# A change to a kernel

A Trainium2 kernel in raw Bass. Each change is traced through the code before it is run; then its result is given, and at the end why.

## The inputs

From the reference program:

~~~python
kernel_name = 'mk_adaln_d2_jaxref_r8_111f4b'
~~~

The reference program's inputs, by name, type and shape:

~~~text
L0_attn_x: float32 [8, 512, 128]
L0_attn_w_qkv: float32 [128, 384]
L0_attn_b_qkv: float32 [384]
L0_attn_w_proj: float32 [128, 128]
L0_attn_b_proj: float32 [128]
L0_ffn_W1: float32 [8, 256, 128]
L0_ffn_b1: float32 [8, 256]
L0_ffn_W2: float32 [8, 128, 256]
L0_ffn_b2: float32 [8, 128]
L0_ffn_Wg: float32 [8, 128]
L0_ffn_bg: float32 [8]
L0_c: float32 [8, 128]
L0_wmod: float32 [128, 768]
L1_attn_Wq: float32 [128, 768]
L1_attn_Wk: float32 [128, 768]
L1_attn_Wv: float32 [128, 1536]
L1_attn_Wg: float32 [128, 1536]
L1_attn_Wo: float32 [1536, 128]
L1_attn_conv_q: float32 [768, 4]
L1_attn_conv_k: float32 [768, 4]
L1_attn_conv_v: float32 [1536, 4]
L1_attn_Wgk: float32 [128, 12]
L1_attn_Wb: float32 [128, 12]
L1_attn_b_b: float32 [12]
L1_attn_A_log: float32 [12]
L1_attn_dt_bias: float32 [12]
L1_attn_g_norm_weight: float32 [128]
L1_ffn_router_w: float32 [128, 8]
L1_ffn_w1: float32 [128, 512]
L1_ffn_b1: float32 [512]
L1_ffn_w2: float32 [512, 128]
L1_ffn_b2: float32 [128]
L1_c: float32 [8, 128]
L1_wmod: float32 [128, 768]
~~~

## The kernel

This version passes the check below. Parts that the changes do not touch are left out, as marked.

~~~python
from contextlib import ExitStack
import concourse.bass as bass
from concourse import mybir
F32 = mybir.dt.float32
BF16 = mybir.dt.bfloat16
U32 = mybir.dt.uint32
ALU = mybir.AluOpType
ACT = mybir.ActivationFunctionType
AX = mybir.AxisListType
P = 128
MASKED = -1.0e30
ENTER, LEAVE = (0, 3), 4
# ... lines 13 to 19 stand in the diff
    "top_d": 1, "top_e": 1, "comb_ready": 1, "ct_ps": 1, "ct_sb": 1, "b2_ps": 1, "hid_ps": 16, "hid_sb": 16,
    "moe_ps": 8, "moe_acc": 8, "gb_ps": 1, "gb_z": 1, "gb_e": 1, "gk_ready": 1, "z_ps": 24, "tap0": 24, "taps": 24, "taps_added": 24,
# ... lines 22 to 31 stand in the diff
    return b * IN_ROW[signal.name] + ahead * IN_ROW[signal.name] + k
def wide(ap, shape):
    return ap.unsqueeze(len(ap.shape)).to_broadcast(shape)
def adaln_two_layers(nc, L0_attn_x, L0_attn_w_qkv, L0_attn_b_qkv, L0_attn_w_proj, L0_attn_b_proj, L0_ffn_W1, L0_ffn_b1,
# ... lines 36 to 39 left out
    NB, T, D = L0_attn_x.shape
    NT = T // P
# ... lines 42 to 47 left out
    HD, DK, DV = 12, 64, 128
    NP = HD // 2
    NG, GH = 3, 4
    NL, LH = 2, 6
    L_16, L_SB, L_PS = 3 * NL, 5 * NL, 8 * NL
    HS = [slice(0, 8, 2), slice(1, 8, 2), slice(8, 12)]
    BEFORE = [2, 2, 3]
    BY_ROWS = [(1, 0), (0, 0), (2, 1), (0, 1), (2, 3), (0, 2), (1, 1), (0, 3), (1, 2), (2, 0), (1, 3), (2, 2)]
    FIRST, LAST = (1, 0, 2), (7, 10, 11)
    UPPER_DONE, LOWER_FROM = 4, 9
    NQK, NCV = 2 * NP, 2 * NP + HD
# ... lines 59 to 61 left out
    with ExitStack() as ctx:
        def sb(name, shape, dt=F32):
            return ctx.enter_context(nc.sbuf_tensor(name, shape, dt))
        def dram(name, shape, dt=F32):
            return nc.dram_tensor(name, shape, dt).ap()
        banks = ctx.enter_context(nc.psum_tensor("bank", [P, 8 * 512], F32))
        PS = [banks[:, 512 * i:512 * (i + 1)] for i in range(8)]
        def sig(name):
            return ctx.enter_context(nc.semaphore(name))
# ... lines 71 to 93 left out
        conv = sb("conv", [P, NCV, 4])
# ... lines 95 to 120 left out
        qk_t = vq[:, 0:NQK * T].rearrange("p (n t) -> p n t", t=T)
# ... lines 122 to 128 left out
        HW = HD * P
        arena = sb("arena", [P, 14 * HW])
# ... lines 131 to 137 left out
        dec_a, bm_a, ub_a, t_a, x_a, rb_a, qse_a, dl_a, ob_a = [carve(HW) for _ in range(9)]
        ktok, sd_a = carve(HW // 2), carve(HW // 2)
        kd = kd_a.rearrange("p (i h d) -> p i h d", i=2, h=HD)
        pt = pt_a.rearrange("p (i h w) -> p i h w", i=2, h=HD)
# ... lines 142 to 145 left out
        rb, qse, dl, ob = heads(rb_a), heads(qse_a), heads(dl_a), heads(ob_a)
# ... lines 147 to 153 stand in the diff
        u32 = sb("u32", [P, HD, 32])
        u64 = sb("u64", [P, HD, DK])
        bm2 = sb("bm2", [P, HD, P])
        def gate(c):
            return ogt if c + 1 < NT else bm2
# ... lines 159 to 164 left out
        beta = sb("beta", [P, NT, HD])
        dec = sb("dec", [P, NT, 2, HD])
        neg_dec = sb("neg_dec", [P, NT, HD])
        dec_end = sb("dec_end", [P, NT, NP])
        ssq = sb("ssq", [P, NT, 2 * HD])
        rn = sb("rn", [P, NT, 2 * HD])
        fac = sb("fac", [P, 3, HD])
# ... lines 172 to 209 left out
        first_in, consts_in, masks_made, spare_made, spare_rows, silu_c, prologue_ps, gates_made, weights_turned, rows_out, weights_out = [
            ctx.enter_context(nc.semaphore(n)) for n in
# ... lines 212 to 218 left out
        ln_var, ln_rstd, ln_xn, ln_ps, h_ready = [sig(n) for n in ("ln_var", "ln_rstd", "ln_xn", "ln_ps", "h_ready")]
        dve_step, act_step = sig("dve_step"), sig("act_step")
        qk_ps, qk_f, qk_parts, rest_made, v_ps, v_ready = [sig(n) for n in (
            "qk_ps", "qk_f", "qk_parts", "rest_made", "v_ps", "v_ready")]
# ... lines 223 to 232 left out
        z_ps, tap0, taps, taps_added, qkv_t, vt_ps, v_tok = [sig(n) for n in (
            "z_ps", "tap0", "taps", "taps_added", "qkv_t", "vt_ps", "v_tok")]
        gm_ready, small_ps, kt_ps, qt_ps, dec_ready, k_sq, q_sq = [sig(n) for n in (
            "gm_ready", "small_ps", "kt_ps", "qt_ps", "dec_ready", "k_sq", "q_sq")]
        k_ss, q_ss, k_norm, q_norm, beta_ready, v_scaled, kd_ready = [sig(n) for n in (
            "k_ss", "q_ss", "k_norm", "q_norm", "beta_ready", "v_scaled", "kd_ready")]
# ... lines 239 to 244 stand in the diff
            "ks_ps", "r_ready", "qs_ps", "qse_ready", "yd_ps", "dl_ready", "pd_ps", "o_ready", "su_ps", "sd_ready", "s_ready")]
        gt_ps, gate_ready, osq_ready, ot_ready, of_ready, on_ready, og_ready, og_ps, ogt_ready, wo_ps, wo_done = [
            sig(n) for n in ("gt_ps", "gate_ready", "osq_ready", "ot_ready", "of_ready", "on_ready", "og_ready", "og_ps",
# ... lines 248 to 256 left out
        UNITS = [(t, range(hs.start + HG * i, hs.stop + HG * i)) for i in range(2) for t, hs in HALF]
# ... lines 258 to 274 left out
        def z_bank(n):
            return PS[2 + n % 3]
        def vt_bank(i):
# ... lines 278 to 284 stand in the diff
            return few_banks if c < 2 else PS[2:5]
        def g_banks(c):
            return few_banks if c < 2 else PS[0:3]
        def qk2_banks(c):
            return few_banks if c < 2 else PS[3:6]
        low_banks, high_banks, ks_banks, su_banks = PS[0:3], PS[3:6], PS[5:8], PS[6:8]
# ... lines 291 to 293 left out
        def gate_banks(c):
            return [[PS[7], PS[6], PS[2]], [PS[7], PS[2], PS[6]], [PS[2], PS[7], PS[6]], [PS[3], PS[6], PS[7]]][c]
        def level_bank(s, g):
            return PS[s % 2 * 4 + g]
# ... lines 298 to 332 stand in the diff
        act_stops = [NQK + 1, NQK + 5, NQK + 9, NCV]
# ... lines 334 to 337 left out
            return [range(a, z) for a, z in zip([0] + stops, stops)]
# ... lines 339 to 364 stand in the diff
            (w1[:, :], L1_ffn_w1), (w2[:, :, :], L1_ffn_w2.rearrange("(j p) n -> p j n", p=P)),
# ... lines 366 to 402 left out
        def _(pe):
# ... lines 404 to 466 left out
            with pe.Fori(0, NB) as b:
# ... lines 468 to 474 left out
                def lower():
                    lowers[0] += 1
                    return at(b, lower_ps, lowers[0])
# ... lines 478 to 650 left out
                def to_rows(c, first, done, banks):
                    for i, lot in enumerate((range(0, 4), range(4, NP))):
# ... lines 653 to 656 left out
                        last.then_inc(done, 1)
                def keys(c):
                    if c == 0:
# ... lines 660 to 671 stand in the diff
                    if c == 1:
                        pe.wait_ge(pt_ready, at(b, pt_ready, NG))
                        keep_warm(5, 22)
                    to_rows(c, 0, qt_ps, q_banks(c))
                def mask(c):
                    pe.wait_ge(gm_ready, at(b, gm_ready, c + 1))
                    for g in range(NG):
                        if c == 0 and g == 0:
# ... lines 680 to 685 stand in the diff
                def key_row(g, j):
                    h = range(HD)[HS[g]][j]
                    return h, slice(DK * (h % 2), DK * (h % 2) + DK)
                def key_products(c, banks, with_first, done, ready):
                    sl = slice(c * P, (c + 1) * P)
# ... lines 691 to 712 left out
                def attend(c):
                    def multiplied(g):
                        if c < 2:
                            pe.wait_ge(gd_ready, at(b, gd_ready, NG * c + g + 1))
                    key_products(c, qk2_banks(c), 0, qk2_ps, multiplied)
# ... lines 718 to 724 stand in the diff
                        pe.wait_ge(gd_ready, at(b, gd_ready, NG * (c + 2)))
                        pe.wait_ge(pt_ready, at(b, pt_ready, NG * (c + 2)))
# ... lines 727 to 779 left out
                def gate_proj(c):
# ... lines 781 to 790 left out
                    else:
                        pe.wait_ge(gate_ready, at(b, gate_ready, NG * c))
                        gate_group(c, 1)
# ... lines 794 to 836 stand in the diff
                            pe.wait_ge(dl_ready, at(b, dl_ready, NG * c + (2 if i == 0 else 3)))
                            ps = su_banks[i]
                            for n in lot:
                                for s in range(2):
# ... lines 841 to 846 stand in the diff
                        pe.wait_ge(qse_ready, at(b, qse_ready, NG * c + g + 1))
                        ps = low_banks[g]
                        for j, h in enumerate(range(HD)[HS[g]]):
                            last = mm(ps[:, j * P:(j + 1) * P], pt[:, c % 2, h, :], dl[:, h, :], start=True, stop=True)
                        last.then_inc(pd_ps, 1)
                def turn_out(c):
                    if c + 1 == NT:
                        keep_warm(7, 4)
                    if c + 1 < NT:
# ... lines 856 to 862 stand in the diff
                        for j in range(GH):
                            last = tr(ps[:, j * P:(j + 1) * P], og[:, GH * g + j, :], ident[:, :])
                        last.then_inc(og_ps, 1)
                def project(c):
# ... lines 867 to 870 left out
                    pe.wait_ge(ogt_ready, at(b, ogt_ready, NG * (c + 1)))
                    for h in range(HD):
                        last = mm(ps[:, 0:D], ogt[:, h, :], wo[:, h, :], start=(h == 0), stop=(h == HD - 1))
# ... lines 874 to 880 stand in the diff
                        walk[name](c)
# ... lines 882 to 904 left out
        def _(dve):
# ... lines 906 to 940 left out
            def step():
                steps[0] += 1
                return at(row[0], dve_step, steps[0])
# ... lines 944 to 1002 left out
            with dve.Fori(0, NB) as b:
# ... lines 1004 to 1103 left out
                def convolve(i):
                    for n in lots(tap_stops)[i]:
                        dve.wait_ge(tap0, at(b, tap0, n + 1))
                        ps, a = z_bank(n), acc[:, n % 4, :]
                        for k in (2, 3):
                            ins = V.scalar_tensor_tensor(a[:, k:T], ps[:, 0:T - k], conv[:, n, 3 - k:4 - k], a[:, k:T], ALU.mult, ALU.add)
                            if k < 3:
                                ins.then_inc(dve_step, 1)
                                dve.wait_ge(dve_step, step())
# ... lines 1113 to 1133 stand in the diff
                        V.tensor_tensor(bms[c % 2][:, hs, :], g_banks(c)[g][:, :].rearrange("p (h t) -> p h t", h=GH), dt[:, hs, :], ALU.mult).then_inc(gd_ready, 1)
                def attend(c):
                    for g, hs in enumerate(HS):
                        dve.wait_ge(qk2_ps, at(b, qk2_ps, NG * c + g + 1))
                        V.tensor_tensor(pt[:, c % 2, hs, :], qk2_banks(c)[g][:, :].rearrange("p (h t) -> p h t", h=GH), dt[:, hs, :], ALU.mult).then_inc(pt_ready, 1)
                def subst(c):
# ... lines 1140 to 1153 left out
                def levels(c):
                    dve.wait_ge(t_in, at(b, t_in, 16 * 16 * (c + 1)))
                    for s in range(3):
                        for g in range(NL):
# ... lines 1158 to 1160 left out
                            if s == 0:
                                if c == 0 and g == 0:
                                    dve.wait_ge(z_ps, at(b, z_ps, NCV))
                                ins = V.tensor_tensor(ub[:, hs, :], ps, mask16d[:, :].unsqueeze(1).to_broadcast([P, LH, DK]), ALU.mult)
                            elif s == 1:
# ... lines 1166 to 1169 left out
                                V.tensor_tensor(xw[0:DK, hs, 0:DK], x16[0:DK, hs, :], ps[0:DK], ALU.subtract)
                                ins = V.tensor_tensor(xw[DK:P, hs, DK:P], x16[DK:P, hs, :], ps[DK:P], ALU.subtract)
# ... lines 1172 to 1178 stand in the diff
                        ps = ks_banks[g]
# ... lines 1180 to 1185 stand in the diff
                            dve.wait_ge(su_ps, at(b, su_ps, 2 * c + i + 1))
                            if i == 0:
                                dve.wait_ge(qs_ps, at(b, qs_ps, NG * (c + 1)))
                            ns = slice(4 * i, min(4 * i + 4, NP))
                            n = ns.stop - ns.start
                            V.tensor_tensor(state[:, ns, :], su_banks[i][:, 0:n * DV].rearrange("p (n v) -> p n v", n=n), sdec[:, ns, :], ALU.add).then_inc(s_ready, 1)
                    for g, hs in enumerate(HS):
                        dve.wait_ge(pd_ps, at(b, pd_ps, NG * c + g + 1))
                        dve.wait_ge(qse_ready, at(b, qse_ready, NG * c + g + 1))
                        if c and g == 0:
                            dve.wait_ge(og_ready, at(b, og_ready, c))
                        V.tensor_tensor(ob[:, hs, :], low_banks[g][:, :].rearrange("p (h t) -> p h t", h=GH), qse[:, hs, :], ALU.add).then_inc(o_ready, 1)
                def rms(c):
                    dve.wait_ge(osq_ready, at(b, osq_ready, c + 1))
                    V.reduce_sum(fac[:, 0, :], osq, AX.X).then_inc(dve_step, 1)
# ... lines 1201 to 1209 left out
                def square(c):
# ... lines 1211 to 1216 left out
                def scale(c):
                    dve.wait_ge(of_ready, at(b, of_ready, c + 1))
# ... lines 1219 to 1225 stand in the diff
                            hs = slice(GH * g, GH * (g + 1))
                            V.tensor_tensor(og[:, hs, :], og[:, hs, :], wide(fac[:, 1, hs], [P, GH, DV]), ALU.mult).then_inc(on_ready, 1)
                def project(c):
# ... lines 1229 to 1231 left out
                    dve.wait_ge(wo_ps, at(b, wo_ps, c + 1))
                    V.tensor_tensor(wide_x(c), wo_bank(c)[:, 0:D], gates[:, 2, :], ALU.mult).then_inc(dve_step, 1)
                    dve.wait_ge(dve_step, step())
# ... lines 1235 to 1241 stand in the diff
                    walk[stage.__name__] = lambda ahead, stage=stage: stage(b, ahead)
                for name, c in dve_stages:
# ... lines 1244 to 1293 left out
        def _(act):
            A = nc.scalar
# ... lines 1296 to 1307 left out
            def step():
                steps[0] += 1
                return at(row[0], act_step, steps[0])
# ... lines 1311 to 1329 left out
            with act.Fori(0, NB) as b:
# ... lines 1331 to 1409 left out
                def values(i):
                    for n in range(LAST_V, NCV) if i else ():
                        copy_v(n - NQK)
                def keys(c):
                    if c:
                        act.wait_ge(kd_ready, at(b, kd_ready, c))
                    for i, n in enumerate((512, 256)):
# ... lines 1417 to 1427 stand in the diff
                    act.wait_ge(act_step, step())
                    A.activation(rn[:, c, HD:2 * HD], ssq[:, c, HD:2 * HD], ACT.Exp, scale=0.5).then_inc(act_step, 1)
                    act.wait_ge(act_step, step())
                    A.activation(ssq[:, c, HD:2 * HD], ssq[:, c, HD:2 * HD], ACT.Exp, scale=-1.0).then_inc(k_norm, 1)
                def query_scale(c):
# ... lines 1433 to 1442 left out
                def levels(c):
                    lower = [(slice(32, 64), slice(0, 32)), (slice(96, P), slice(64, 96))]
                    for s in range(3, 8):
                        for g in range(NL):
# ... lines 1447 to 1458 left out
                            elif s == 6:
                                ins = A.copy(u64[DK:P, hs, :], ps[DK:P])
                            else:
                                ins = A.mul(xw[0:DK, hs, DK:P], ps[0:DK], -1.0)
                            ins.then_inc(lv_sb, 1)
                def gate_silu(c):
                    nc.scalar.preload_act_table_set("silu_and_others")
                    for g in range(NG):
                        act.wait_ge(gt_ps, at(b, gt_ps, NG * c + g + 1))
                        if c == 2 and g == 0:
# ... lines 1469 to 1487 stand in the diff
                        A.activation(osq[:, hs, :], ob[:, hs, :], ACT.Square).then_inc(osq_ready, 1)
                def rms(c):
# ... lines 1490 to 1493 left out
                def project(c):
                    act.wait_ge(o_ready, at(b, o_ready, NG * (c + 1)))
                    for g in range(NG):
# ... lines 1497 to 1503 stand in the diff
                        walk[name](c)
# ... lines 1505 to 1514 left out
        def _(pool):
# ... lines 1516 to 1580 left out
            with pool.Fori(0, NB) as b:
# ... lines 1582 to 1587 left out
                def convolve(i):
# ... lines 1589 to 1591 left out
                def mask(c):
                    if c == 0:
                        pool.wait_ge(gk_ready, at(b, gk_ready, 1))
# ... lines 1595 to 1602 stand in the diff
                        G.tensor_tensor(bms[c % 2][:, hs, :], bms[c % 2][:, hs, :], wide(beta[:, c, hs], [P, GH, P]), ALU.mult).then_inc(bm_ready, 1)
                    pool.wait_ge(dec_ready, at(b, dec_ready, 1))
                    pool.wait_ge(k_sq, at(b, k_sq, 2 * (c + 1)))
# ... lines 1606 to 1612 stand in the diff
                def levels(c):
                    if c == 0:
                        pool.wait_ge(qkv_t, at(b, qkv_t, NCV))
# ... lines 1616 to 1625 stand in the diff
                    pool.wait_ge(yd_ps, at(b, yd_ps, NG * (c + 1)))
# ... lines 1627 to 1645 stand in the diff
                    if name in walk and (name, c) != ("rms", NT - 1):
                        walk[name](c)
        @block.sync
        def _(sp):
# ... lines 1650 to 1687 left out
            with sp.Fori(0, NB) as b:
# ... lines 1689 to 1698 left out
                sp.dma_start(wconv[:, 2 * nq:2 * nq + nv], L1_attn_Wv).then_inc(wc_in, 16)
# ... lines 1700 to 1706 stand in the diff
                    sp.wait_ge(b_out, at(b, b_out, 16 * NBK * (c + 1)))
                    sp.dma_start(blk[:, :], b_bounce.rearrange("q h j i -> (q h) (j i)")).then_inc(b_in, 16)
# ... lines 1709 to 1725 left out
def kernel(**inputs):
# ... lines 1727 to 1732 left out
    for name in _INS:
        a = _np.ascontiguousarray(inputs[name])
        arrays[f"in_{name}_dram"] = a
        args.append(nc.dram_tensor(f"in_{name}_dram", a.shape, _mybir.dt.from_np(a.dtype), kind="ExternalInput").ap())
    shape, dtype = _OUT
    args.append(nc.dram_tensor("out_dram", shape, _mybir.dt.from_np(_np.dtype(dtype)), kind="ExternalOutput").ap())
# ... lines 1739 to 1741 left out
~~~

## The check

Each version is built for the chip and then run in the instruction-level simulator with its race detector on. The run must end, and the outputs must be finite and agree with the reference within bounds. A version can fail by a data race, a semaphore race, a deadlock, NaN or inf, wrong values, a read of memory that it has not written, or a refusal by the build. The simulator fills memory that was never written with NaN and refuses most reads of bytes that still belong to an earlier tile. The race detector takes semaphore waits and drains, with what follows from them, as order. Queue order serves between TensorE's matmuls and transposes, except in the row-tile case below; on another engine it does not order a compute instruction's write after an earlier compute instruction's read, whatever the distance. It also counts as data races, when nothing orders them, two engines on one PSUM bank and 32-partition quadrant, reads included; two matmuls from different row tiles of one tiling mode into one bank and quadrant; and two Pool instructions in which different Q7 cores both read or both write the same 16 partitions, the cores being counted from each operand's start partition. A wait on an engine's compute instruction covers its earlier compute instructions. Most reads of SBUF or PSUM bytes last written under another tensor's name are refused, padding included.

## Change 1, to the kernel above

~~~diff
--- before.py
+++ after.py
@@ -13,7 +13,7 @@
 EXP_LN = "natural_log_exp_and_others"
 IN_ROW = {
     "x_in": 16, "b2_gated": 1, "bp_gated": 1, "x_biased": 1, "w_in": 32, "wc_in": 48, "gates_in": 16, "v_pads": 1, "xin_free": 1, "x_done": 1, "out_sent": 16,
-    "ln_var": 4, "ln_rstd": 4, "ln_xn": 4, "ln_ps": 4, "h_ready": 4, "dve_step": 215, "act_step": 21, "pool_step": 0,
+    "ln_var": 4, "ln_rstd": 4, "ln_xn": 4, "ln_ps": 4, "h_ready": 4, "dve_step": 219, "act_step": 21, "pool_step": 0,
     "qk_ps": 2, "qk_f": 2, "qk_parts": 6, "rest_made": 4, "v_ps": 1, "v_ready": 1, "parts_out_q": 144, "parts_out_k": 144, "stacks_in_low": 32, "stacks_in_high": 32, "s_ps": 22,
     "s_max": 22, "m_parts": 2, "m_ps": 2, "m_sb": 2, "m_out": 32, "m_in_0": 16, "m_in_1": 16, "st_ps": 48,
     "p_ready": 48, "pv_ps": 4, "y_sb": 4, "yt_ps": 4, "y_norm": 4, "y2_ps": 1, "y2_sb": 1, "proj_ps": 1, "lg_ps": 1,
@@ -22,10 +22,10 @@
     "qkv_t": 24, "vt_ps": 12, "v_tok": 12, "gm_ready": 4, "small_ps": 1, "kt_ps": 8, "qt_ps": 8, "dec_ready": 1,
     "k_sq": 8, "q_sq": 8, "k_ss": 4, "q_ss": 4, "k_norm": 4, "q_norm": 4, "beta_ready": 4, "v_scaled": 4, "kd_ready": 4, "lower_ps": 16, "l_ps": 12,
     "dt_ready": 12, "g_ps": 12, "gd_ready": 12, "qk2_ps": 12, "pt_ready": 12,
-    "bm_ready": 12, "b_out": 512, "b_in": 64, "t_ready": 4, "t_out": 128, "t_in": 1024, "x_zero": 1, "lv_ps": 64, "lv_16": 24,
+    "bm_ready": 6, "dt_scaled": 6, "pt_scaled": 12, "b_out": 512, "b_in": 64, "t_ready": 4, "t_out": 128, "t_in": 1024, "x_zero": 1, "lv_ps": 64, "lv_16": 24,
     "lv_sb": 40, "ks_ps": 12, "r_ready": 12, "qs_ps": 12, "qse_ready": 12, "yd_ps": 12, "dl_ready": 12, "pd_ps": 12,
     "o_ready": 12, "su_ps": 6, "sd_ready": 3, "s_ready": 7, "gt_ps": 12, "gate_ready": 12, "osq_ready": 6,
-    "ot_ready": 4, "of_ready": 4, "on_ready": 6, "og_ready": 6, "og_ps": 12, "ogt_ready": 12, "wo_ps": 4,
+    "ot_ready": 4, "of_ready": 4, "on_ready": 3, "og_ready": 6, "og_ps": 12, "ogt_ready": 12, "wo_ps": 4,
     "wo_done": 4, "rt_ps": 1, "rt_d": 1, "rt_e": 1, "rt_ready": 1, "f_ps": 4, "f_sb": 4, "f2_ps": 1,
 }
 def at(b, signal, k, ahead=0):
@@ -147,7 +147,9 @@
         osq, og = rb, heads(t_a)
         ogt = sb("ogt", [P, HD, P])
         sdec = sd_a.rearrange("p (n v) -> p n v", n=NP)
-        ksq, qsq = dl_a[:, 0:HW // 2], dl_a[:, HW // 2:HW]
+        def squares(c):
+            a = dl_a if c < 2 else qse_a
+            return a[:, 0:HW // 2], a[:, HW // 2:HW]
         state = sb("state", [P, NP, DV])
         t16 = sb("t16", [P, HD, DK])
         x16 = sb("x16", [P, HD, DK])
@@ -239,6 +241,7 @@
         lower_ps = sig("lower_ps")
         l_ps, dt_ready, g_ps, gd_ready, qk2_ps, pt_ready, bm_ready = [sig(n) for n in (
             "l_ps", "dt_ready", "g_ps", "gd_ready", "qk2_ps", "pt_ready", "bm_ready")]
+        dt_scaled, pt_scaled = sig("dt_scaled"), sig("pt_scaled")
         b_out, b_in, t_ready, t_out, t_in = [sig(n) for n in ("b_out", "b_in", "t_ready", "t_out", "t_in")]
         x_zero, lv_ps, lv_16, lv_sb, lv_go = [sig(n) for n in ("x_zero", "lv_ps", "lv_16", "lv_sb", "lv_go")]
         ks_ps, r_ready, qs_ps, qse_ready, yd_ps, dl_ready, pd_ps, o_ready, su_ps, sd_ready, s_ready = [sig(n) for n in (
@@ -278,7 +281,7 @@
             return PS[6 + i % 2]
         dec_bank, few_banks = PS[5], [PS[0], PS[1], PS[5]]
         def k_banks(c):
-            return few_banks if c == 1 else PS[6:8]
+            return [PS[6:8], few_banks, PS[2:4], PS[2:4]][c]
         def q_banks(c):
             return PS[0:2] if c else PS[6:8]
         def l_banks(c):
@@ -298,35 +301,6 @@
         def f_bank(j):
             return PS[6 + j % 2]
         f2_bank = PS[5]
-        stages = []
-        for c in range(NT):
-            if c:
-                stages.append(("gate", c - 1))
-            stages.append(("levels", c))
-            if c == 0:
-                stages += [("values", 1), ("scale_v", 0)]
-            if c + 1 == NT:
-                stages += [("enter_stats", 1), ("rms", c - 1), ("enter_norm", 1), ("enter_h", 1), ("gate", c)]
-            elif c:
-                stages.append(("rms", c - 1))
-            if c + 1 < NT:
-                stages.append(("subst", c + 1))
-            if c:
-                stages.append(("scale", c - 1))
-            if c + 1 == NT:
-                stages += [("enter_q", 1), ("enter_k", 1), ("enter_qkv", 1)]
-            if c + 2 < NT:
-                stages += [(name, c + 2) for name in ("keys", "queries", "key_scale", "query_scale", "mask")]
-            stages.append(("scan", c))
-            if c == 0:
-                stages.append(("scale_v", 1))
-            if c + 1 == NT:
-                stages.append(("square", c))
-            if c:
-                stages.append(("project", c - 1))
-            if c + 2 < NT:
-                stages += [("gram", c + 2), ("attend", c + 2), ("scale_v", c + 2)]
-        stages += [("rms", NT - 1), ("scale", NT - 1), ("project", NT - 1)]
         Z_LEAD = 3
         TOK_LAG, V_LAG = 6, 3
         LAST_V = NCV - 4
@@ -339,26 +313,38 @@
         first = [(name, 0) for name in ("mask", "keys", "key_scale", "gram", "queries", "query_scale", "attend")]
         second = [(name, 1) for name in ("keys", "queries", "key_scale", "query_scale", "mask")]
         pe_stages = ([("conv", 0)] + first[1:4] + [("conv", 1)] + first[4:] + [("conv", 2)] + second
-                     + [("conv", 3), ("values", 0), ("gram", 1), ("attend", 1), ("conv", 4)] + stages)
-        for c in range(NT):
-            pe_stages.insert(pe_stages.index(("project", c)), ("turn_out", c))
-        pe_stages.insert(pe_stages.index(("gram", 2)), ("gate_first", 0))
-        for c in range(1, NT):
-            pe_stages.insert(pe_stages.index(("gate", c)), ("gate_first", c))
-        pe_stages.remove(("gram", 3))
-        pe_stages.insert(pe_stages.index(("project", 0)), ("gram", 3))
-        pe_stages.remove(("gate_first", 2))
-        pe_stages.insert(pe_stages.index(("project", 1)), ("gate_first", 2))
-        act_stages = [("conv", 0)] + first + [("conv", 1)] + second + [("conv", 2), ("conv", 3)] + stages
-        dve_stages = [("conv", 0)] + first + [("conv", 1)] + second[:2] + [("subst", 0)] + second[2:] + [("conv", 2), ("gram", 1), ("attend", 1)] + stages
-        dve_stages.remove(("gram", 3))
-        dve_stages.insert(dve_stages.index(("project", 0)), ("gram", 3))
+                     + [("conv", 3), ("values", 0), ("gram", 1), ("attend", 1), ("conv", 4)])
+        pe_stages += [("levels", 0), ("values", 1), ("keys", 2), ("queries", 2), ("key_part", 0), ("mask", 2), ("unknowns", 0), ("query_part", 0),
+                      ("outputs", 0), ("gate_first", 0), ("gram", 2), ("attend", 2), ("gate", 0)]
+        pe_stages += [("levels", 1), ("keys", 3), ("queries", 3), ("key_part", 1), ("mask", 3), ("unknowns", 1), ("query_part", 1),
+                      ("outputs", 1), ("turn_out", 0), ("gram", 3), ("project", 0), ("attend", 3), ("gate_first", 1), ("gate", 1)]
+        pe_stages += [("levels", 2), ("key_part", 2), ("query_part", 2), ("unknowns", 2),
+                      ("outputs", 2), ("turn_out", 1), ("gate_first", 2), ("project", 1), ("gate", 2)]
+        pe_stages += [("levels", 3), ("enter_norm", 1), ("gate_first", 3), ("gate", 3), ("enter_qkv", 1),
+                      ("key_part", 3), ("query_part", 3), ("unknowns", 3), ("outputs", 3),
+                      ("turn_out", 2), ("project", 2), ("turn_out", 3), ("project", 3)]
+        act_stages = [("conv", 0)] + first + [("conv", 1)] + second + [("conv", 2), ("conv", 3)]
+        act_stages += [("levels", 0), ("values", 1), ("keys", 2), ("queries", 2), ("mask", 2),
+                       ("unknowns", 0), ("key_scale", 2), ("query_scale", 2), ("query_part", 0)]
+        act_stages += [("gate", 0), ("levels", 1), ("rms", 0), ("keys", 3), ("queries", 3), ("mask", 3),
+                       ("unknowns", 1), ("key_scale", 3), ("query_scale", 3), ("query_part", 1), ("project", 0)]
+        act_stages += [("gate", 1), ("rms", 1), ("levels", 2), ("query_part", 2), ("unknowns", 2), ("project", 1)]
+        act_stages += [("gate", 2), ("levels", 3), ("enter_stats", 1), ("rms", 2), ("enter_norm", 1), ("enter_h", 1), ("gate", 3),
+                       ("enter_q", 1), ("enter_k", 1), ("enter_qkv", 1), ("query_part", 3), ("unknowns", 3),
+                       ("square", 3), ("project", 2), ("rms", 3), ("scale", 3), ("project", 3)]
+        dve_stages = [("conv", 0)] + first + [("conv", 1)] + second[:2] + [("subst", 0)] + second[2:] + [("conv", 2), ("gram", 1), ("attend", 1)]
+        dve_stages += [("levels", 0), ("subst", 1), ("keys", 2), ("differences", 0), ("queries", 2), ("key_scale", 2),
+                       ("outputs", 0), ("gram", 2), ("attend", 2)]
+        dve_stages += [("levels", 1), ("rms", 0), ("subst", 2), ("differences", 1), ("keys", 3), ("queries", 3), ("scale", 0), ("key_scale", 3),
+                       ("outputs", 1), ("gram", 3), ("project", 0), ("attend", 3), ("rms", 1)]
+        dve_stages += [("levels", 2), ("subst", 3), ("differences", 2), ("scale", 1), ("outputs", 2), ("project", 1)]
+        dve_stages += [("levels", 3), ("enter_stats", 1), ("rms", 2), ("enter_norm", 1), ("enter_h", 1), ("scale", 2), ("enter_qkv", 1),
+                       ("differences", 3), ("outputs", 3), ("square", 3), ("project", 2), ("scale", 3), ("project", 3)]
         pool_stages = [("mask", 0), ("conv", 0), ("gram", 0), ("mask", 1), ("conv", 1), ("gram", 1), ("mask", 2)]
-        for name, c in stages:
-            if name != "mask":
-                pool_stages.append((name, c))
-            if name == "gram" and c + 1 < NT:
-                pool_stages.append(("mask", c + 1))
+        pool_stages += [("levels", 0), ("scale_v", 0), ("decay_state", 0), ("scale_queries", 0), ("scale_v", 1), ("scale_decays", 2),
+                        ("scale_queries", 1), ("gram", 2), ("mask", 3), ("scale_v", 2), ("rms", 0)]
+        pool_stages += [("decay_state", 1), ("scale_decays", 3), ("rms", 1), ("gram", 3), ("scale_v", 3)]
+        pool_stages += [("decay_state", 2), ("rms", 2), ("enter_q", 1), ("enter_k", 1), ("enter_qkv", 1), ("scale", 3)]
         const_loads = [
             (wproj[:, :], L0_attn_w_proj),
             (wo[:, :, :], L1_attn_Wo.rearrange("(h v) n -> v h n", h=HD)), (wgate[:, :], L1_attn_Wg),
@@ -660,12 +646,7 @@
                         pe.wait_ge(qkv_t, at(b, qkv_t, NQK))
                     elif c == 1:
                         pe.wait_ge(pt_ready, at(b, pt_ready, NG))
-                    else:
-                        pe.wait_ge(lv_sb, at(b, lv_sb, L_SB * (c - 1)))
-                    if c == 2:
-                        pe.wait_ge(v_tok, at(b, v_tok, HD))
                     elif c > 2:
-                        pe.wait_ge(s_ready, at(b, s_ready, 2 * (c - 2) + 1))
                         pe.wait_ge(gate_ready, at(b, gate_ready, NG * (c - 2)))
                     to_rows(c, NP, kt_ps, k_banks(c))
                 def queries(c):
@@ -680,6 +661,8 @@
                             pe.wait_ge(dec_ready, at(b, dec_ready, 1))
                         elif c == 1 and g == 0:
                             pe.wait_ge(q_sq, at(b, q_sq, 2 * (c + 1)))
+                        elif g == 0:
+                            pe.wait_ge(k_sq, at(b, k_sq, 2 * (c + 1)))
                         ps = l_banks(c)[g]
                         mm(ps[:, :], later[:, :], gm[:, GH * g:GH * (g + 1), :].rearrange("p h w -> p (h w)"), start=True, stop=False)
                         mm(ps[:, :], ident_bf[:, :], mask_k[:, :, :].rearrange("p h w -> p (h w)"), start=False, stop=True).then_inc(l_ps, 1)
@@ -718,7 +701,8 @@
                 def levels(c):
                     n16, nsb = L_16 * c, L_SB * c
                     pe.wait_ge(t_in, at(b, t_in, 16 * 16 * (c + 1)))
-                    pe.wait_ge(bm_ready, at(b, bm_ready, NG * (c + 1)))
+                    if c >= 2:
+                        pe.wait_ge(gd_ready, at(b, gd_ready, NG * (c + 1)))
                     if c == 0:
                         pe.wait_ge(taps, at(b, taps, NCV))
                     if c + 1 < NT:
@@ -794,43 +778,47 @@
                         gate_group(c, 2)
                 def gate_group(c, g):
                     mm(gate_banks(c)[g][:, :], h_t[:, c * P:(c + 1) * P], wgate[:, g * 512:(g + 1) * 512], start=True, stop=True).then_inc(gt_ps, 1)
-                def scan(c):
+                def state_products(c, first, done, banks):
                     sl = slice(c * P, (c + 1) * P)
+                    for n, (g, j) in enumerate(BY_ROWS):
+                        if n == LOWER_FROM:
+                            pe.wait_ge(lower_ps, lower())
+                        h, rows = key_row(g, j)
+                        last = mm(banks[g][:, j * P:(j + 1) * P], qk_t[rows, first + h // 2, sl], state[rows, h // 2, :], start=True, stop=True)
+                        if n == UPPER_DONE:
+                            last.then_inc(lower_ps, 1)
+                        if n == LAST[g]:
+                            last.then_inc(done, 1)
+                def key_part(c):
                     pe.wait_ge(s_ready, at(b, s_ready, 2 * c + 1))
                     if c + 1 == NT:
                         pe.wait_ge(h_ready, at(b, h_ready, ENTER[1] + 1))
+                    pe.wait_ge(lv_sb, at(b, lv_sb, L_SB * (c + 1)))
+                    if c == 0:
+                        pe.wait_ge(v_tok, at(b, v_tok, HD))
+                    else:
+                        pe.wait_ge(gate_ready, at(b, gate_ready, NG * (c if c + 1 < NT else NT)))
+                    state_products(c, NP, ks_ps, ks_banks)
+                def query_part(c):
                     if c + 2 < NT:
-                        pe.wait_ge(k_sq, at(b, k_sq, 2 * (c + 3)))
-                    else:
-                        pe.wait_ge(lv_sb, at(b, lv_sb, L_SB * (c + 1)))
-                        pe.wait_ge(gate_ready, at(b, gate_ready, NG * (c if c + 1 < NT else NT)))
-                    for name, done, banks in (("ks", ks_ps, ks_banks), ("qs", qs_ps, low_banks)):
-                        if name == "qs" and c + 2 < NT:
-                            pe.wait_ge(q_sq, at(b, q_sq, 2 * (c + 3)))
-                            pe.wait_ge(dt_ready, at(b, dt_ready, NG * (c + 3)))
-                        elif name == "qs" and c + 1 == NT:
-                            pe.wait_ge(qk_f, at(b, qk_f, 2, 1))
-                            pe.wait_ge(v_ready, at(b, v_ready, 1, 1))
-                        for n, (g, j) in enumerate(BY_ROWS):
-                            if n == LOWER_FROM:
-                                pe.wait_ge(lower_ps, lower())
-                            h, rows = key_row(g, j)
-                            lhs = qk_t[rows, (NP if name == "ks" else 0) + h // 2, sl]
-                            last = mm(banks[g][:, j * P:(j + 1) * P], lhs, state[rows, h // 2, :], start=True, stop=True)
-                            if n == UPPER_DONE:
-                                last.then_inc(lower_ps, 1)
-                            if n == LAST[g]:
-                                last.then_inc(done, 1)
+                        pe.wait_ge(q_sq, at(b, q_sq, 2 * (c + 3)))
+                        pe.wait_ge(dt_ready, at(b, dt_ready, NG * (c + 3)))
+                    elif c + 1 == NT:
+                        pe.wait_ge(qk_f, at(b, qk_f, 2, 1))
+                        pe.wait_ge(v_ready, at(b, v_ready, 1, 1))
+                    state_products(c, 0, qs_ps, low_banks)
+                def unknowns(c):
                     for g in range(NG):
-                        if g == 0 and c + 2 < NT:
-                            pe.wait_ge(lv_sb, at(b, lv_sb, L_SB * (c + 1)))
                         if g == 0 and c == 0:
                             pe.wait_ge(x_zero, at(b, x_zero, 1))
+                        if g < 2 and c + 2 < NT:
+                            pe.wait_ge(dt_ready, at(b, dt_ready, NG * (c + 2) + g + 2))
                         pe.wait_ge(r_ready, at(b, r_ready, NG * c + g + 1))
                         ps = high_banks[g]
                         for j, h in enumerate(range(HD)[HS[g]]):
                             last = mm(ps[:, j * P:(j + 1) * P], xw[:, h, :], rb[:, h, :], start=True, stop=True)
                         last.then_inc(yd_ps, 1)
+                def outputs(c):
                     if c + 1 < NT:
                         pe.wait_ge(kd_ready, at(b, kd_ready, c + 1))
                         for i, lot in enumerate((range(0, 4), range(4, NP))):
@@ -841,6 +829,8 @@
                                     last = mm(ps[DK * s:DK * (s + 1), n % 4 * DV:(n % 4 + 1) * DV], kd[:, c % 2, 2 * n + s, :],
                                               dl[:, 2 * n + s, :], start=True, stop=True)
                             last.then_inc(su_ps, 1)
+                    if c < 2:
+                        pe.wait_ge(pt_scaled, at(b, pt_scaled, 6 * (c + 1)))
                     for g in range(NG):
                         if c + 1 == NT:
                             pe.wait_ge(dl_ready, at(b, dl_ready, NG * c + g + 1))
@@ -856,7 +846,7 @@
                         pe.wait_ge(og_ready, at(b, og_ready, c + 1))
                     for g in range(NG):
                         if c + 1 == NT:
-                            pe.wait_ge(on_ready, at(b, on_ready, c + g + 1))
+                            pe.wait_ge(on_ready, at(b, on_ready, g + 1))
                         if g == 0 and c + 2 < NT:
                             pe.wait_ge(s_ready, at(b, s_ready, 2 * c + 5))
                         ps = og_banks[g]
@@ -874,7 +864,8 @@
                     last.then_inc(wo_ps, 1)
                 walk = {"conv": convolve, "values": values, "keys": keys, "queries": queries, "mask": mask, "gram": gram, "attend": attend,
                         "levels": levels, "project": project,
-                        "gate_first": gate_first, "gate": gate_proj, "turn_out": turn_out, "scan": scan,
+                        "gate_first": gate_first, "gate": gate_proj, "turn_out": turn_out, "key_part": key_part, "query_part": query_part,
+                        "unknowns": unknowns, "outputs": outputs,
                         "enter_norm": lambda ahead: enter_norm(b, ahead), "enter_qkv": lambda ahead: enter_qkv(b, ahead)}
                 for name, c in pe_stages:
                     if name in walk:
@@ -1113,21 +1104,25 @@
                         ins.then_inc(taps, 1)
                 def keys(c):
                     dve.wait_ge(k_sq, at(b, k_sq, 2 * c + 2))
-                    V.reduce_sum(ssq[:, c, HD:2 * HD], ksq.rearrange("p (h d) -> p h d", d=DK), AX.X).then_inc(k_ss, 1)
+                    V.reduce_sum(ssq[:, c, HD:2 * HD], squares(c)[0].rearrange("p (h d) -> p h d", d=DK), AX.X).then_inc(k_ss, 1)
                 def queries(c):
                     dve.wait_ge(q_sq, at(b, q_sq, 2 * c + 2))
-                    V.reduce_sum(ssq[:, c, 0:HD], qsq.rearrange("p (h d) -> p h d", d=DK), AX.X).then_inc(q_ss, 1)
+                    V.reduce_sum(ssq[:, c, 0:HD], squares(c)[1].rearrange("p (h d) -> p h d", d=DK), AX.X).then_inc(q_ss, 1)
                 def key_scale(c):
                     if c == 0:
                         dve.wait_ge(dec_ready, at(b, dec_ready, 1))
                         V.tensor_scalar(neg_dec[:, :, :], dec[:, :, 0, :], -1.0, None, ALU.mult)
                     dve.wait_ge(k_norm, at(b, k_norm, c + 1))
-                    V.tensor_tensor(beta[:, c, :], beta[:, c, :], ssq[:, c, HD:2 * HD], ALU.mult).then_inc(beta_ready, 1)
+                    V.tensor_tensor(beta[:, c, :], beta[:, c, :], ssq[:, c, HD:2 * HD], ALU.mult).then_inc(dve_step, 1)
+                    dve.wait_ge(dve_step, step())
+                    V.tensor_tensor(dec[:, c, 1, :], dec[:, c, 1, :], beta[:, c, :], ALU.mult).then_inc(beta_ready, 1)
                 def gram(c):
                     for g, hs in enumerate(HS):
                         dve.wait_ge(g_ps, at(b, g_ps, NG * c + g + 1))
-                        if g != 1:
+                        if c < 2 and g != 1:
                             dve.wait_ge(dt_ready, at(b, dt_ready, NG * c + BEFORE[g]))
+                        elif g != 1:
+                            dve.wait_ge(dt_scaled, at(b, dt_scaled, NG * (c - 2) + BEFORE[g]))
                         if c >= 2 and g == 0:
                             dve.wait_ge(lv_ps, at(b, lv_ps, L_PS * (c - 2) + 7 * NL))
                             dve.wait_ge(b_out, at(b, b_out, 16 * NBK * (c - 1)))
@@ -1172,7 +1167,7 @@
                             else:
                                 ins = V.tensor_tensor(tw[:, hs, :], t16[:, hs, :], ps, ALU.subtract)
                             ins.then_inc(lv_16, 1)
-                def scan(c):
+                def differences(c):
                     dve.wait_ge(v_scaled, at(b, v_scaled, c + 1))
                     for g in range(NG):
                         dve.wait_ge(ks_ps, at(b, ks_ps, NG * c + g + 1))
@@ -1180,6 +1175,7 @@
                         for j, h in enumerate(range(HD)[HS[g]]):
                             ins = V.scalar_tensor_tensor(rb[:, h, :], ps[:, j * P:(j + 1) * P], neg_dec[:, c, h:h + 1], v_all[:, c, h, :], ALU.mult, ALU.add)
                         ins.then_inc(r_ready, 1)
+                def outputs(c):
                     if c + 1 < NT:
                         dve.wait_ge(sd_ready, at(b, sd_ready, c + 1))
                         for i in range(2):
@@ -1219,7 +1215,10 @@
                     V.tensor_tensor(fac[:, 1, :], fac[:, 1, :], fac[:, 2, :], ALU.mult).then_inc(dve_step, 1)
                     dve.wait_ge(dve_step, step())
                     if c + 1 < NT:
-                        V.tensor_tensor(ob, ob, wide(fac[:, 1, :], [P, HD, DV]), ALU.mult).then_inc(on_ready, 1)
+                        dve.wait_ge(gate_ready, at(b, gate_ready, NG * (c + 1)))
+                        for h in range(HD):
+                            last = V.scalar_tensor_tensor(og[:, h, :], ob[:, h, :], fac[:, 1, h:h + 1], gate(c)[:, h, :], ALU.mult, ALU.mult)
+                        last.then_inc(og_ready, 1)
                     else:
                         for g in range(NG):
                             dve.wait_ge(og_ready, at(b, og_ready, c + g + 1))
@@ -1235,7 +1234,7 @@
                     V.tensor_tensor(xs[:, c, :], xs[:, c, :], wide_x(c), ALU.add).then_inc(wo_done, 1)
                 def wide_x(c):
                     return xn[:, c, :]
-                walk = {"conv": convolve, "keys": keys, "queries": queries, "key_scale": key_scale, "gram": gram, "attend": attend, "subst": subst, "levels": levels, "scan": scan, "rms": rms, "scale": scale,
+                walk = {"conv": convolve, "keys": keys, "queries": queries, "key_scale": key_scale, "gram": gram, "attend": attend, "subst": subst, "levels": levels, "differences": differences, "outputs": outputs, "rms": rms, "scale": scale,
                         "project": project}
                 walk["square"] = square
                 for stage in (enter_stats, enter_norm, enter_h, enter_qkv):
@@ -1417,11 +1416,11 @@
                         act.wait_ge(kt_ps, at(b, kt_ps, 2 * c + i + 1))
                         ps = k_banks(c)[i]
                         A.copy(ktok[:, 512 * i:512 * i + n], ps[:, 0:n])
-                        A.activation(ksq[:, 512 * i:512 * i + n], ps[:, 0:n], ACT.Square).then_inc(k_sq, 1)
+                        A.activation(squares(c)[0][:, 512 * i:512 * i + n], ps[:, 0:n], ACT.Square).then_inc(k_sq, 1)
                 def queries(c):
                     for i, n in enumerate((512, 256)):
                         act.wait_ge(qt_ps, at(b, qt_ps, 2 * c + i + 1))
-                        A.activation(qsq[:, 512 * i:512 * i + n], q_banks(c)[i][:, 0:n], ACT.Square).then_inc(q_sq, 1)
+                        A.activation(squares(c)[1][:, 512 * i:512 * i + n], q_banks(c)[i][:, 0:n], ACT.Square).then_inc(q_sq, 1)
                 def key_scale(c):
                     act.wait_ge(k_ss, at(b, k_ss, c + 1))
                     A.activation(ssq[:, c, HD:2 * HD], ssq[:, c, HD:2 * HD], ACT.Ln, bias=eps6[:, 0:1]).then_inc(act_step, 1)
@@ -1469,19 +1468,17 @@
                             act.wait_ge(wo_ps, at(b, wo_ps, c))
                         A.activation(gate(c)[:, GH * g:GH * (g + 1), :].rearrange("p h v -> p (h v)"), gate_banks(c)[g][:, :], ACT.Silu).then_inc(gate_ready, 1)
                     nc.scalar.preload_act_table_set(EXP_LN)
-                def scan(c):
+                def query_part(c):
                     for g in range(NG):
                         act.wait_ge(qs_ps, at(b, qs_ps, NG * c + g + 1))
                         ps = low_banks[g]
                         for j, h in enumerate(range(HD)[HS[g]]):
                             ins = A.mul(qse[:, h, :], ps[:, j * P:(j + 1) * P], dec[:, c, 0, h:h + 1])
                         ins.then_inc(qse_ready, 1)
+                def unknowns(c):
                     for g in range(NG):
                         act.wait_ge(yd_ps, at(b, yd_ps, NG * c + g + 1))
-                        ps = high_banks[g]
-                        for j, h in enumerate(range(HD)[HS[g]]):
-                            ins = A.mul(dl[:, h, :], ps[:, j * P:(j + 1) * P], beta[:, c, h:h + 1])
-                        ins.then_inc(dl_ready, 1)
+                        A.copy(dl[:, HS[g], :], high_banks[g][:, :].rearrange("p (h v) -> p h v", h=GH)).then_inc(dl_ready, 1)
                 def square(c):
                     for g, hs in enumerate(HS):
                         act.wait_ge(o_ready, at(b, o_ready, NG * c + g + 1))
@@ -1497,7 +1494,7 @@
                         act.wait_ge(og_ps, at(b, og_ps, NG * c + g + 1))
                         A.copy(ogt[:, GH * g:GH * (g + 1), :], og_banks[g][:, :].rearrange("p (h t) -> p h t", h=GH)).then_inc(ogt_ready, 1)
                 walk = {"conv": convolve, "values": values, "keys": keys, "queries": queries, "key_scale": key_scale, "query_scale": query_scale,
-                        "mask": mask, "levels": levels, "gate": gate_silu, "scan": scan, "square": square, "rms": rms, "project": project,
+                        "mask": mask, "levels": levels, "gate": gate_silu, "query_part": query_part, "unknowns": unknowns, "square": square, "rms": rms, "project": project,
                         "enter_stats": lambda ahead: enter_stats(b, ahead), "enter_qkv": lambda ahead: enter_qkv(b, ahead)}
                 for name, c in act_stages:
                     if name in walk:
@@ -1595,8 +1592,14 @@
                     else:
                         pool.wait_ge(l_ps, at(b, l_ps, NG * c))
                     G.tensor_tensor(gm[:, :, :], upto[:, :].unsqueeze(1).to_broadcast([P, HD, P]), wide(gk[:, c, :], [P, HD, P]), ALU.mult).then_inc(gm_ready, 1)
+                def scale_decays(c):
+                    pool.wait_ge(beta_ready, at(b, beta_ready, c + 1))
+                    for g in range(NG):
+                        hs = slice(GH * g, GH * (g + 1))
+                        pool.wait_ge(dt_ready, at(b, dt_ready, NG * c + g + 1))
+                        G.tensor_tensor(dt[:, hs, :], dt[:, hs, :], wide(beta[:, c, hs], [P, GH, P]), ALU.mult).then_inc(dt_scaled, 1)
                 def gram(c):
-                    for g, hs in enumerate(HS):
+                    for g, hs in enumerate(HS if c < 2 else ()):
                         pool.wait_ge(gd_ready, at(b, gd_ready, NG * c + g + 1))
                         if g == 0:
                             pool.wait_ge(beta_ready, at(b, beta_ready, c + 1))
@@ -1606,7 +1609,7 @@
                     if c >= 2:
                         pool.wait_ge(su_ps, at(b, su_ps, 2 * (c - 1)))
                     G.tensor_tensor(kd[:, c % 2, :, :], ktok.rearrange("p (h d) -> p h d", d=DK), wide(dec[:, c, 1, :], [P, HD, DK]), ALU.mult).then_inc(kd_ready, 1)
-                def scan(c):
+                def decay_state(c):
                     if c + 1 < NT:
                         pool.wait_ge(s_ready, at(b, s_ready, 2 * c + 1))
                         G.tensor_tensor(sdec, state[:, :, :], wide(dec_end[:, c, :], [P, NP, DV]), ALU.mult).then_inc(sd_ready, 1)
@@ -1616,10 +1619,12 @@
                         pool.wait_ge(gm_ready, at(b, gm_ready, 3))
                         zero = v_pad[DK:P, 1:2].unsqueeze(1).to_broadcast([P - DK, HD, DK])
                         G.tensor_tensor(xw[DK:P, :, 0:DK], zero, zero, ALU.mult).then_inc(x_zero, 1)
+                        pool.wait_ge(x_zero, at(b, x_zero, 1))
+                def scale_queries(c):
+                    pool.wait_ge(pt_ready, at(b, pt_ready, NG * (c + 1)))
+                    G.tensor_tensor(pt[:, c, :, :], pt[:, c, :, :], wide(beta[:, c, :], [P, HD, P]), ALU.mult).then_inc(pt_scaled, 6)
                 def scale_v(c):
                     pool.wait_ge(v_tok, at(b, v_tok, HD))
-                    if c == 0:
-                        pool.wait_ge(x_zero, at(b, x_zero, 1))
                     pool.wait_ge(k_norm, at(b, k_norm, c + 1))
                     G.tensor_tensor(v_all[:, c, :, :], v_all[:, c, :, :], wide(rn[:, c, HD:2 * HD], [P, HD, DV]), ALU.mult).then_inc(v_scaled, 1)
                 def rms(c):
@@ -1627,19 +1632,14 @@
                     pool.wait_ge(o_ready, at(b, o_ready, NG * (c + 1)))
                     G.tensor_tensor(osq, ob, ob, ALU.mult).then_inc(osq_ready, 1)
                 def scale(c):
-                    if c + 1 < NT:
-                        pool.wait_ge(on_ready, at(b, on_ready, c + 1))
-                        pool.wait_ge(gate_ready, at(b, gate_ready, NG * (c + 1)))
-                        G.tensor_tensor(og, ob, gate(c)[:, :, :], ALU.mult).then_inc(og_ready, 1)
-                    else:
-                        for g in range(NG):
-                            hs = slice(GH * g, GH * (g + 1))
-                            pool.wait_ge(gate_ready, at(b, gate_ready, NG * c + g + 1))
-                            if g == 0:
-                                pool.wait_ge(o_ready, at(b, o_ready, NG * NT))
-                            pool.wait_ge(og_ps, at(b, og_ps, NG * c))
-                            G.tensor_tensor(og[:, hs, :], ob[:, hs, :], gate(c)[:, hs, :], ALU.mult).then_inc(og_ready, 1)
-                walk = {"conv": convolve, "mask": mask, "gram": gram, "levels": levels, "scale_v": scale_v, "scan": scan, "rms": rms, "scale": scale,
+                    for g in range(NG):
+                        hs = slice(GH * g, GH * (g + 1))
+                        pool.wait_ge(gate_ready, at(b, gate_ready, NG * c + g + 1))
+                        if g == 0:
+                            pool.wait_ge(o_ready, at(b, o_ready, NG * NT))
+                        pool.wait_ge(og_ps, at(b, og_ps, NG * c))
+                        G.tensor_tensor(og[:, hs, :], ob[:, hs, :], gate(c)[:, hs, :], ALU.mult).then_inc(og_ready, 1)
+                walk = {"conv": convolve, "mask": mask, "gram": gram, "levels": levels, "scale_v": scale_v, "decay_state": decay_state, "scale_decays": scale_decays, "scale_queries": scale_queries, "rms": rms, "scale": scale,
                         "enter_qkv": lambda ahead: enter_qkv(b, ahead), "enter_q": lambda ahead: enter_q(b, ahead),
                         "enter_k": lambda ahead: enter_k(b, ahead)}
                 for name, c in pool_stages:
@@ -1700,7 +1700,10 @@
                 maxima(b, 1)
                 tokens(b, 1)
                 for c in range(NT):
-                    sp.wait_ge(bm_ready, at(b, bm_ready, NG * (c + 1)))
+                    if c < 2:
+                        sp.wait_ge(bm_ready, at(b, bm_ready, NG * (c + 1)))
+                    else:
+                        sp.wait_ge(gd_ready, at(b, gd_ready, NG * (c + 1)))
                     for q in range(NBK):
                         r = slice(BS * q, BS * (q + 1))
                         sp.dma_start(b_bounce[q].rearrange("h j i -> j h i"), bms[c % 2][r, :, r]).then_inc(b_out, 16)
~~~

### Trace

1. Inventory, in the diff's order.
 - `IN_ROW`: `dve_step` 219, `bm_ready` 6, `on_ready` 3; new `dt_scaled` 6 and `pt_scaled` 12.
 - `squares(c)`: `dl_a` for c<2, `qse_a` after.
 - `k_banks(2)` and `k_banks(3)` become PS[2:4].
 - The shared `stages` list becomes explicit lists per engine.
 - PE: `keys` loses waits, `mask` gains `k_sq`, `levels` loses `bm_ready`, `scan` splits in four, `on_ready` counts g+1.
 - DVE: `key_scale` folds beta into `dec[:, c, 1, :]`; `gram` waits `dt_scaled`; `scan` splits; `scale` writes `og`.
 - ACT: `squares`, split scan, and `dl` becomes a plain copy.
 - Pool: new `scale_decays` and `scale_queries`; `gram` loops only for c<2; `scale` only for c=3.
 - SP: `gd_ready` for c>=2.

2. Counts. `key_scale` adds one `dve_step` for each of four chunks: 215+4=219. `bm_ready` is 2·3, `dt_scaled` 2·3, `pt_scaled` 2·6. `on_ready` comes only from scale(3), three times, and PE waits 1, 2, 3. `og_ready` is three from DVE and three from Pool. `lower_ps` is still used four times per chunk. All agree.

3. Is the algebra kept? Old `dl` = y·beta fed `pt` and `kd`, with beta on the key partition. Now `kd` takes `dec1`·beta, and `pt` takes beta through `scale_queries` (c<2) or through scaled `dt` (c>=2). The same scaled `dt` supplies beta to `bms` for c>=2, while Pool still multiplies it for c<2. Neither path multiplies twice. DVE's `on_ready` product of `ob` and `fac` is merged with the gate. The values match.

4. Is beta ready where it is used? `key_scale` puts `beta_ready` on the second product, after a `dve_step` wait. Pool `gram(2)` has no such wait, but `scale_decays(2)` stands earlier with `pool.wait_ge(beta_ready, at(b, beta_ready, c + 1))`. `scale_queries(0)` and `(1)` follow Pool gram(0) and gram(1), which waited for it at g==0.

5. `dt`. DVE gram(2) waits `dt_scaled` 2, then 3. HS[0] and HS[1] touch heads 0..7 (groups 0 and 1), HS[2] group 2, so both waits suffice. attend(2) comes after them. ACT's mask wait before rewriting `dt` is left out; whichever reader wait it makes through `pt_ready` also covers Pool's scaling.

6. `pt`. Pool rewrites `pt[:, c]` after `pt_ready` 3(c+1); PE waits `pt_scaled` 6, then 12, before the pd products. attend(2) overwrites slot 0 only after `qk2_ps` 7, which PE issues after outputs(0).

7. PSUM around keys and mask. levels ends with s=6 in PS0,1 and s=7 in PS4,5. keys(2) uses PS2,3, last held by z banks, and PE waited `taps` 24. queries(2) uses PS0,1; s=7 is built from the ACT copies of s=6, though the exact wait lines are left out. mask(2) uses PS2,3,4: `k_sq` 6 frees 2 and 3, and key_part(0)'s `lv_sb` 10 frees 4. keys(3) waits `gate_ready` 3 for PS2; PS3 is free by `dt_ready` 9, `dl_ready` 3 and the `pt_ready` 9 of levels(1).

8. unknowns(0) writes PS3, 4, 5. g=0 waits `dt_ready` 6+0+2=8, the reader of l bank PS3; g=1 waits 9 for PS4. `r_ready` 1 says DVE has read ks bank PS5. query_part(0) in PS0..2 waits `q_sq` 6 and `dt_ready` 9. For c=1 the numbers are 11, 12, 8 and 12. For c=2 and 3, key_part waited `lv_sb` 30 or 40 and `gate_ready` 6 or 12. key_part in PS5..7 has `v_tok` at c=0 and `s_ready` 2c+1 afterwards. No PE write was found on a bank with an open reader.

9. `qse_a` as squares. ACT keys(2)/queries(2) write it; DVE reduces; ACT key_scale(2) and query_scale(2) stand before query_part(0), which writes `qse`. `k_ss` 3 closes the key part; query_scale's body is left out, its signal is `q_ss`. The reverse direction at c=3: DVE outputs(0) reads `qse`, and ACT rms(0) precedes keys(3), downstream of Pool rms(0)'s `o_ready` 3.

10. Does DVE's `og` write collide? `og` is `heads(t_a)`, possibly shared with a levels buffer. For scale(1), ACT rms(1) now precedes levels(2), so `of_ready` proves less than before. However DVE differences(2) precedes scale(1) and waits `ks_ps` 9, issued by PE after levels(2). scale(0) follows differences(1); scale(2) waits ACT rms(2), which follows ACT levels(3). Against PE turn_out(c-1): `gate_ready` 3(c+1) comes from ACT gate(c), after project(c-1) that waited `og_ps`. This holds for c=1 and 2.

11. `og_ready` has two incrementers. Could they mix? Pool scale(3) waits `og_ps` 9, which needs turn_out(2), which waited `og_ready` 3. DVE's increments are therefore complete, and no wait can be met by the wrong one. `ob`: outputs(c) waits `og_ready` c, produced by scale(c-1), earlier in the DVE list for c=1,2,3.

12. `rb`/`osq`: differences(1) follows rms(0), differences(2) rms(1), differences(3) rms(2), each with a step wait after the reduction. `ogt` for gate(1): PE gate_first(1) follows project(0); gate(2) waits `wo_ps` 2.

13. Deadlock, chunk 0. Pool scale_v(0) needs `v_tok`, supplied by values(1). scale_decays(2) needs `beta_ready` 3: DVE differences(0), then queries(2) and key_scale(2); ACT unknowns(0) needs PE unknowns(0), which needs `r_ready`. Pool gram(2) needs `su_ps` 2, and PE increments it before waiting `pt_scaled` 6, already issued by scale_queries(0). No cycle.

14. Chunk 1. Pool mask(3) needs `l_ps` 9. DVE rms(0) needs Pool rms(0), after scale_v(2), needing `k_norm` 3. ACT keys(3) needs `kd_ready` 3 from Pool gram(2). PE key_part(1) does not need ACT keys(3). Pool scale_decays(3) needs `dt_ready` 12 and `beta_ready` 4, both upstream of DVE gram(3). turn_out(0) needs `s_ready` 5 from outputs(1), listed before gram(3). Pool rms(1) needs `o_ready` 6. Chunk 2: turn_out(1) needs `s_ready` 7 from outputs(2), with decay_state(2) earlier. Chunk 3 keeps the old relative order. All progress.

15. Removed `bm_ready` in PE levels: for c<2, `t_in` follows the SP stores that waited `bm_ready`; for c>=2, `gd_ready` is explicit. DVE gram(2) overwriting `bms[0]` waits `b_out` and `lv_ps`.

16. Operand rules. The ACT copy reads PSUM and writes strided `dl` heads in SBUF. Pool touches only SBUF. An increment of 6 on a Pool instruction is unusual; the Trainium skill says compute semaphores go by 1, and no printed line uses another step on compute. That is a residual doubt about the builder, not a demonstrated fault.

17. Weighing. No fault was followed to an end. The riskiest new access is DVE's write of `og` in scale(1) over `t_a`, closed by `dve.wait_ge(ks_ps, at(b, ks_ps, NG * c + g + 1))` in differences(2), together with `gate_ready`. Left-out waits and the prefetch stages on Pool, which lost scale(2)'s waits, leave some risk of a race. The forecast is a pass.

Verdict before the run: it passes the check (chance of passing: 80 in 100).

### Result

The version passed the check. It also gave the right result on a Trainium2 chip.

## Why change 1 passed

A near version failed with a data race:

~~~text
RaceCondition: Single-core race (core 0)
WRITE(arena) without proper synchronization with prior op READ(arena) which is DVE instruction #490, but this WRITE is only synchronized with DVE instructions through #489.
[cut]
~~~

From that version to this one:

~~~diff
--- before.py
+++ after.py
@@ -1189,4 +1189,6 @@
                         dve.wait_ge(pd_ps, at(b, pd_ps, NG * c + g + 1))
                         dve.wait_ge(qse_ready, at(b, qse_ready, NG * c + g + 1))
+                        if c and g == 0:
+                            dve.wait_ge(og_ready, at(b, og_ready, c))
                         V.tensor_tensor(ob[:, hs, :], low_banks[g][:, :].rearrange("p (h t) -> p h t", h=GH), qse[:, hs, :], ALU.add).then_inc(o_ready, 1)
                 def rms(c):
~~~

The tight place is `ob`. DVE `scale(c)` now reads it in twelve `V.scalar_tensor_tensor(og[:, h, :], ob[:, h, :], ...)` instructions. DVE `outputs(c + 1)` writes it again on the same engine.

The check's stated rule decides: queue order on an engine other than TensorE does not order a write after an earlier read.

The dangerous trip is chunk 2, where `dve_stages` has `("scale", 1), ("outputs", 2)` adjacent. `r_ready` from `differences(2)` precedes those reads, so the chain through `yd_ps`, `dl_ready` and `pd_ps` does not cover them. At chunk 1, `key_scale(3)` lies between, with its own `dve_step` wait. At chunk 3, `r_ready` from `differences(3)` comes after `scale(2)`.

`dve.wait_ge(og_ready, at(b, og_ready, c))` closes chunk 2: value 2 comes from the last of `scale(1)`'s reads, and a wait covers earlier instructions.

The near version lacks exactly this wait, and its message names a write to `arena` after DVE read #490, ordered only through #489. Likely #489 is the `fac` product waited for by `dve_step`, #490 the head 0 read, and the write the `g == 0` add over heads 0, 2, 4, 6.

In the kernel before the change the same line ordered the add after Pool's read of `ob`.

The trace in hindsight. The forecast was right. Step 11 decided it: "outputs(c) waits `og_ready` c, produced by scale(c-1)". It names the right line, but does not say that the line must order a same-engine write after a read, nor that chunk 2 has no other cover. Step 17 ranked `og` over `t_a` as the riskiest instead. 

The result settles step 16's doubt: `then_inc(pt_scaled, 6)` on a Pool instruction built, passed and ran correctly on the chip. It also settles step 17's doubt about left-out waits, for this check. Steps 5, 7, 9 and 12 rested partly on left-out lines.

To carry over. When a read moves from another engine onto the engine that later overwrites the buffer, check for each trip that a wait covers that read before the write. A wait kept from the old cross-engine order may be the only one.
